# Softmax reciprocal broadcast in two DMAs per unit, and negated row maxima written straight into the transpose buffer

A Trainium2 kernel in raw Bass, reviewed for correctness before it was run.

## The reference

~~~python
import numpy as np
import jax
import jax.numpy as jnp
def _softmax(x, axis=-1):
    return jax.nn.softmax(x, axis=axis)
def _gelu(x):
    return jax.nn.gelu(x, approximate=True)
def _silu(x):
    return jax.nn.silu(x)
def _sigmoid(x):
    return jax.nn.sigmoid(x)
def _layernorm(x, axis=-1, eps=1e-05):
    m = jnp.mean(x, axis=axis, keepdims=True)
    v = jnp.var(x, axis=axis, keepdims=True)
    return (x - m) / jnp.sqrt(v + eps)
def _scatter_add(tgt, idx, src, axis=0):
    return tgt.at[idx].add(src)
def _segment_sum(src, seg, n):
    return jax.ops.segment_sum(src, seg, n)
kernel_name = 'mk_seq_preln_d1_jaxref_r8_549cf1'
def setup_inputs(seed: int=0):
    np.random.seed(seed)
    _w = jnp.asarray
    def _L0_attn_setup():
        import jax, jax.numpy as jnp
        import numpy as np
        EPS = 1e-05
        HEADS = 16
        DIM_HEAD = 64
        SCALE = DIM_HEAD ** (-0.5)
        def _layernorm(x, g, b):
            mu = jnp.mean(x, axis=-1, keepdims=True)
            var = jnp.var(x, axis=-1, keepdims=True)
            return (x - mu) * jax.lax.rsqrt(var + EPS) * g + b
        key = jax.random.key(seed)
        ks = jax.random.split(key, 4)
        b, n, dim = (2, 256, 128)
        inner = HEADS * DIM_HEAD
        x = jax.random.normal(ks[0], (b, n, dim), dtype=jnp.float32)
        Wq = jax.random.normal(ks[1], (dim, inner), dtype=jnp.float32) * dim ** (-0.5)
        Wkv = jax.random.normal(ks[2], (dim, 2 * DIM_HEAD), dtype=jnp.float32) * dim ** (-0.5)
        Wo = jax.random.normal(ks[3], (inner, dim), dtype=jnp.float32) * inner ** (-0.5)
        return {'x': x, 'ln1_g': jnp.ones((dim,), jnp.float32), 'ln1_b': jnp.zeros((dim,), jnp.float32), 'Wq': Wq, 'Wkv': Wkv, 'Wo': Wo, 'ln2_g': jnp.ones((dim,), jnp.float32), 'ln2_b': jnp.zeros((dim,), jnp.float32)}
    _L0_attn_in = _L0_attn_setup()
    def _L0_ffn_setup():
        import jax, jax.numpy as jnp
        import numpy as np
        H = 128
        F = 512
        E = 8
        TOP_K = 2
        B, S = (1, 256)
        key = jax.random.key(seed)
        k0, k1, k2, k3 = jax.random.split(key, 4)
        hidden_states = jax.random.normal(k0, (B, S, H), dtype=jnp.float32)
        gate_w = jax.random.normal(k1, (E, H), dtype=jnp.float32) * 0.02
        gate_up_w = jax.random.normal(k2, (E, 2 * F, H), dtype=jnp.float32) * 0.02
        down_w = jax.random.normal(k3, (E, H, F), dtype=jnp.float32) * 0.02
        return {'hidden_states': hidden_states, 'gate_w': gate_w, 'gate_up_w': gate_up_w, 'down_w': down_w}
    _L0_ffn_in = _L0_ffn_setup()
    _d = {'L0_attn_x': _L0_attn_in['x'], 'L0_attn_ln1_g': _L0_attn_in['ln1_g'], 'L0_attn_ln1_b': _L0_attn_in['ln1_b'], 'L0_attn_Wq': _L0_attn_in['Wq'], 'L0_attn_Wkv': _L0_attn_in['Wkv'], 'L0_attn_Wo': _L0_attn_in['Wo'], 'L0_attn_ln2_g': _L0_attn_in['ln2_g'], 'L0_attn_ln2_b': _L0_attn_in['ln2_b'], 'L0_ffn_gate_w': _L0_ffn_in['gate_w'], 'L0_ffn_gate_up_w': _L0_ffn_in['gate_up_w'], 'L0_ffn_down_w': _L0_ffn_in['down_w']}
    _x0 = _d['L0_attn_x']
    _d['L0_attn_x'] = jax.random.normal(jax.random.fold_in(jax.random.key(seed), 1), (4, 512, 128), dtype=_x0.dtype)
    del _x0
    return _d
def reference(L0_attn_x, L0_attn_ln1_g, L0_attn_ln1_b, L0_attn_Wq, L0_attn_Wkv, L0_attn_Wo, L0_attn_ln2_g, L0_attn_ln2_b, L0_ffn_gate_w, L0_ffn_gate_up_w, L0_ffn_down_w):
    def _L0_attn_ref(x, ln1_g, ln1_b, Wq, Wkv, Wo, ln2_g, ln2_b):
        import jax, jax.numpy as jnp
        import numpy as np
        EPS = 1e-05
        HEADS = 16
        DIM_HEAD = 64
        SCALE = DIM_HEAD ** (-0.5)
        def _layernorm(x, g, b):
            mu = jnp.mean(x, axis=-1, keepdims=True)
            var = jnp.var(x, axis=-1, keepdims=True)
            return (x - mu) * jax.lax.rsqrt(var + EPS) * g + b
        b, n, dim = x.shape
        xn = _layernorm(x, ln1_g, ln1_b)
        q = xn @ Wq
        kv = xn @ Wkv
        k, v = jnp.split(kv, 2, axis=-1)
        q = q.reshape(b, n, HEADS, DIM_HEAD).transpose(0, 2, 1, 3) * SCALE
        sim = jnp.einsum('bhid,bjd->bhij', q, k)
        attn = jax.nn.softmax(sim.astype(jnp.float32), axis=-1).astype(x.dtype)
        out = jnp.einsum('bhij,bjd->bhid', attn, v)
        out = out.transpose(0, 2, 1, 3).reshape(b, n, HEADS * DIM_HEAD)
        return _layernorm(out @ Wo, ln2_g, ln2_b)
    def _L0_ffn_ref(hidden_states, gate_w, gate_up_w, down_w):
        import jax, jax.numpy as jnp
        import numpy as np
        H = 128
        F = 512
        E = 8
        TOP_K = 2
        B, S = (1, 256)
        b, s, h = hidden_states.shape
        x = hidden_states.reshape(-1, h)
        router_logits = x @ gate_w.T
        probs = jax.nn.softmax(router_logits.astype(jnp.float32), axis=-1)
        topw, sel = jax.lax.top_k(probs, TOP_K)
        topw = topw / jnp.sum(topw, axis=-1, keepdims=True)
        topw = topw.astype(x.dtype)
        combine = jnp.sum(jax.nn.one_hot(sel, E, dtype=x.dtype) * topw[..., None], axis=1)
        gu = jnp.einsum('th,efh->etf', x, gate_up_w)
        gate, up = (gu[..., :F], gu[..., F:])
        hact = up * jax.nn.gelu(gate, approximate=False)
        expert_out = jnp.einsum('etf,ehf->eth', hact, down_w)
        out = jnp.einsum('eth,te->th', expert_out, combine)
        return out.reshape(b, s, h)
    x = L0_attn_x
    x = x + _L0_attn_ref(_layernorm(x, axis=-1), L0_attn_ln1_g, L0_attn_ln1_b, L0_attn_Wq, L0_attn_Wkv, L0_attn_Wo, L0_attn_ln2_g, L0_attn_ln2_b)
    x = x + _L0_ffn_ref(_layernorm(x, axis=-1), L0_ffn_gate_w, L0_ffn_gate_up_w, L0_ffn_down_w)
    return x
_drawn_inputs = setup_inputs
def setup_inputs(seed=0):
    import zlib
    import numpy as np
    out = dict(_drawn_inputs(seed))
    spreads = {'L0_attn_ln1_g': (1.0, 0.2),
     'L0_attn_ln1_b': (0.0, 0.1),
     'L0_attn_ln2_g': (1.0, 0.2),
     'L0_attn_ln2_b': (0.0, 0.1)}
    factors = {'L0_ffn_gate_w': 8.0, 'L0_ffn_gate_up_w': 8.0, 'L0_ffn_down_w': 8.0}
    for name, (base, spread) in spreads.items():
        noise = np.random.default_rng([zlib.crc32(name.encode()), seed]).standard_normal(out[name].shape)
        drawn = base * np.exp(spread * noise) if base else spread * noise
        out[name] = jnp.asarray(drawn.astype(out[name].dtype))
    for name, factor in factors.items():
        out[name] = (out[name] * factor).astype(out[name].dtype)
    return out
~~~

## The kernel before

This version passed the check below.

Parts that the change does not touch are left out, as marked.

~~~python
from contextlib import ExitStack
import concourse.bass as bass
from concourse import mybir
F32 = mybir.dt.float32
F32R = mybir.dt.float32r
U32 = mybir.dt.uint32
ALU = mybir.AluOpType
ACT = mybir.ActivationFunctionType
AX_X = mybir.AxisListType.X
P = 128
HEADS = 16
DH = 64
EPS = 1e-5
UH = 8
UP = UH // 2
JT = 4
TOP_K = 2
Q_SLOTS = 10
SUM_SLOTS = 6
RAW_SLOTS = 5
SPREAD = 32
def attention_schedule(units):
    slots, lead = UH * JT, MAX_LEAD
    placed = []
    def place(slot, order, kind, u, a):
        placed.append((slot, order, (kind, u, a)))
    for n, kind in enumerate(IN_STEPS):
        place(FIRST_V_AT if kind in ("V", "VC") else -1000 + n, 4, kind, 0, 0)
        for b in range(1, units // 2):
            place(2 * slots * (b - 1) + IN_AT[n] + (LATER if b == 1 else 0), 4, kind, b, 0)
    for b in range(units // 2 - 1):
        at, lag = (AFTER_AT, 2) if b < units // 2 - 2 else (LATE_AFTER_AT, 0.25)
        for n, kind in enumerate(AFTER_STEPS):
            place(2 * slots * (b + 1) + at[n], 4, kind, b, 0)
        for n in range(TOP_K * JT if b < units // 2 - 2 else EARLY_SENDS):
            place(2 * slots * (b + 1) + at[AFTER_STEPS.index("PLACE")] + lag * n, 4.5, "SEND", b, n)
    for pair in range(units * UP):
        u, p = divmod(pair, UP)
        at = (-30, -11, *FIRST_Q_AT)[pair] if pair < 4 else 8 * pair - 19 - lead
        place(at, 3, "Q", u, p)
        place(at + 1, 3, "QHI", u, p)
        place(-8 if pair == 1 else at + 1, 4, "QLO", u, p)
        for jt in range(JT):
            place(8 * pair + PV_AT[jt], 2, "PV", u, p * JT + jt)
        place(8 * pair + PV_AT[-1] + 1, 1, "RAW", u, p)
    for n in range(units * slots):
        u, a = divmod(n, slots)
        place(n, 0, "EXP", u, a)
        place(n - 15 if n < 12 else (n - 12) // 2 if n < 32 else n - 16 - lead, 1, "MAX", u, a)
    for n, (head, _) in enumerate(shifts(units)):
        place(FIRST_SHIFT_AT[n] if n < 2 else JT * head - lead + 1, 3, "SHIFT", n, 0)
    for u in range(units):
        after = slots * (u + 1)
        if u < units - 1:
            place(after + SUM_AT[0], 5, "SUM", u, 0)
            place(after + SUM_AT[1], 5, "SUM", u, 1)
            for n, kind in enumerate(RECIP_STEPS):
                place(after + RECIP_AT[n], 5, kind, u, 0)
            for c in range(UP):
                place(after + CAST_AT[c], 5, "CAST", u, c)
                place(after + NORM_AT[c], 5, "NORM", u, c)
                place(after + NORM_AT[c] + OUT_LAG, 5, "OUT", u, c)
        else:
            for c, at in enumerate(LAST_SUM_AT):
                place(after + at, 6, "SUM", u, c)
            for n, (kind, a) in enumerate(LAST_STEPS):
                place(after + LAST_SUM_AT[1] + 1, 9 + n, kind, u, a)
    return [step for _, _, step in sorted(placed, key=lambda entry: entry[:2])]
MAX_LEAD = 6
IN_STEPS = ("STAT0", "APPLY0", "XT", "XL", "K", "KL", "V", "VC")
IN_AT = (5, 14, 18, 18, 21, 22, 25, 26)
AFTER_AT = (29, 30, 33, 43, 51, 52, 54, 54, 55, 57, 58, 60, 63, 67, 69, 82, 84, 86, 88)
LATE_AFTER_AT = (29, 30, 33, 41, 45, 47, 48, 48, 49, 50, 52, 53, 54, 55, 56, 58, 59, 60, 61)
PV_AT = (6, 8, 9, 11)
NORM_AT = (14, 17, 19, 22)
OUT_LAG = 5
RECIP_STEPS = ("SUMS", "SPREAD", "RECIP", "GATHER")
RECIP_AT = (6, 6, 9, 9)
CAST_AT = (10.5, 10.5, 12, 12)
SUM_AT = (-7, 5)
LAST_SUM_AT = (-7, 4)
LAST_STEPS = (("SUMS", 0), ("SPREAD", 0), ("RECIP", 0), ("GATHER", 0), ("CAST", 0), ("CAST", 1), ("CAST", 2),
              ("CAST", 3), ("NORM", 0), ("NORM", 1), ("OUT", 0),
              ("NORM", 2), ("OUT", 1), ("NORM", 3), ("OUT", 2), ("OUT", 3))
FIRST_Q_AT = (-3, 3)
FIRST_SHIFT_AT = (-7.5, 2)
FIRST_V_AT = 5
LATER = 8
VECTOR_HEADS = (7,)
WQ_PAIRS = (0, 1, 2, 4, 8)
BUSY = {"start": 20, "K": 8, "MAX": 5, "V": 3, "rows": 1}
def shifts(units):
    return [(0, 2), (2, 2)] + [(head, 4) for head in range(4, units * UH, 4)]
EXPERTS = 8
SLOT = P
ROW = P + 2
NOWHERE = 1 << 20
LIST_TILES = (9, 8)
FIRST_TILES = sum(LIST_TILES)
RAW_TILES = 6
EARLY_ROWS = 2
OPEN = 3
EARLY_SENDS = 0
AFTER_STEPS = ("YT", "YSTAT", "YADD", "XSTAT", "XNORM", "X3T", "LOGIT", "CHOOSE0", "CHOOSE1", "CHOOSE2",
               "CHOOSE3", "CHOOSE4", "CHOOSE5", "RANK", "PLACE", "LIST0", "LIST1", "LIST2", "LIST3")
def kernel_body(nc, x, ln1_g, ln1_b, wq, wkv, wo, ln2_g, ln2_b, gate_wT, gate_upT, downT,
                              eye, head_rows, sum_rows, low_parts, lower, out):
    NB, S, D = x.shape
    T = NB * S
    TPB = S // P
    E = gate_wT.shape[1]
    F = gate_upT.shape[2] // 2
    FC = F // P
    UNITS = NB * HEADS // UH
    PAIRS = HEADS // 2
    SCALE = float(DH) ** -0.5
# ... lines 117 to 119 left out
    sorted_rows = nc.dram_tensor("sorted_rows", [(E + 1) * T, ROW], F32).ap()
    parts = nc.dram_tensor("parts", [TOP_K * T, P], F32).ap()
    recips = nc.dram_tensor("recips", [NB * HEADS // UH, UH * S], F32).ap()
    NT = (TOP_K * T + E * (SLOT - 1)) // SLOT
    REST = NT - FIRST_TILES
    JS = T // SLOT
    for count, batches in ((LIST_TILES[0], NB - 2), (FIRST_TILES, NB - 1)):
        assert count * SLOT < TOP_K * batches * S - E * (SLOT - 1) + SLOT
    LB = NB - 1
    FILLS = (E + 1) * T // S
# ... lines 130 to 133 left out
    with ExitStack() as whole:
        def sb(stack, name, shape, dt=F32):
            return stack.enter_context(nc.sbuf_tensor(name, shape, dt))
        def ps(stack, name, shape):
            return stack.enter_context(nc.psum_tensor(name, shape, F32))
        def sem(name):
            return whole.enter_context(nc.semaphore(name))
# ... lines 141 to 264 left out
        def ln_rsqrt(pool, twice=False):
# ... lines 266 to 272 left out
            link_pool(pool, nc.gpsimd.tensor_tensor(rstd[:, :], var_eps[:, :], minus_half[:, :], ALU.pow))
            nc.gpsimd.tensor_tensor(offset[:, :], neg_mean[:, :], rstd[:, :], ALU.mult).then_inc(ln_rstd, 1)
        def ln_apply(act, dst, src, tiles=range(TPB)):
            count["ln"] += 1
# ... lines 277 to 373 left out
        def last_norms(dve, kind, tiles, bank):
            def moments_of(tile):
# ... lines 376 to 380 left out
                link(dve, last)
                nc.vector.tensor_scalar(var_eps[:, :], moments[:, :, 1], EPS, None, ALU.add).then_inc(ln_stats, 1)
                count["ln_dve"] += 1
                link(dve, nc.vector.tensor_scalar(neg_mean[:, :], moments[:, :, 0], -1.0, None, ALU.mult))
# ... lines 385 to 490 left out
        def list_tiles(dve, kind, n):
# ... lines 492 to 507 left out
            if kind == "LIST1":
                link(dve, nc.vector.tensor_tensor(passed[:, 0:count, :], more_upto[:, :].unsqueeze(1).broadcast_to(links),
                                                  places[:, 0:count].unsqueeze(2).broadcast_to(links), ALU.is_le))
                link(dve, nc.vector.tensor_reduce(tile_e[:, 0:count], passed[:, 0:count, :], AX_X, ALU.add))
                if n:
                    link(dve, nc.vector.tensor_tensor(turned_from[:, :], begun[:, 1:E + 1], begun[:, 0:E], ALU.subtract))
                    link(dve, nc.vector.tensor_tensor(more[:, :], more[:, :], turned_from[:, :], ALU.subtract))
            if kind == "LIST2":
                link(dve, nc.vector.tensor_tensor(passed[:, 0:count, :], passed[:, 0:count, :],
                                                  more[:, :].unsqueeze(1).broadcast_to(links), ALU.mult))
                link(dve, nc.vector.tensor_reduce(tile_j[:, 0:count], passed[:, 0:count, :], AX_X, ALU.add))
                link(dve, nc.vector.tensor_tensor(tile_j[:, 0:count], places[:, 0:count], tile_j[:, 0:count], ALU.subtract))
                if n:
                    link(dve, nc.vector.tensor_tensor(tile_j[:, 0:count], tile_j[:, 0:count],
                                                      begun[:, 0:1].broadcast_to([P, count]), ALU.add))
                if not rest:
                    link(dve, nc.vector.tensor_tensor(begun[:, 0:E], begun[:, 0:E], taken[:, :], ALU.add))
            if kind == "LIST3":
                link(dve, nc.vector.tensor_scalar(tile_j[:, 0:count], tile_j[:, 0:count], float(JS - 1), float(SLOT), ALU.min,
                                                  ALU.mult))
                link(dve, nc.vector.scalar_tensor_tensor(out=tile_j[:, 0:count], in0=tile_e[:, 0:count], scalar=float(T),
                                                         in1=tile_j[:, 0:count], op0=ALU.mult, op1=ALU.add))
                link(dve, nc.vector.tensor_scalar(tile_e[:, 0:count], tile_e[:, 0:count], float(E - 1), None, ALU.min))
                at = slice(first, first + count)
                nc.vector.tensor_copy(tile_at[:, 0, at], tile_e[:, 0:count])
                nc.vector.tensor_copy(tile_at[:, 1, at], tile_j[:, 0:count]).then_inc(tiles_ready, 1)
# ... lines 534 to 536 left out
        def load_gate_up(sp, e):
            sp.dma_start(raw_w[:, e * 2 * F:(e + 1) * 2 * F], gate_upT[e]).then_inc(w_in[e], 16)
        def load_rows(sp, k, dst):
            at = sp.value_load(tile_at[0:1, 1, k:k + 1], min_val=0, max_val=(E + 1) * T - SLOT)
            sp.dma_start(dst, sorted_rows[bass.ds(at, SLOT), :]).then_inc(xs_in[tile_in(k)], 16)
        names = """wkv_in wq_in wo_in ones_set wkv_split wq_split
            x_turned xnT_sb xh_ready xl_ready k_mm kh_ready kl_ready v_mm v_ready
            q_mm q_hi q_lo q_top max_mm max_done mrow_ready score_mm exp_done
            pv_mm raw_ready prob_folded head_sum sum_mm recip_done ao_ready
            out_mm sums_copied spread_in recips_out""".split()
        (wkv_in, wq_in, wo_in, ones_set, wkv_split, wq_split,
         x_turned, xnT_sb, xh_ready, xl_ready, k_mm, kh_ready, kl_ready, v_mm, v_ready,
         q_mm, q_hi, q_lo, q_top, max_mm, max_done, mrow_ready, score_mm, exp_done,
         pv_mm, raw_ready, prob_folded, head_sum, sum_mm, recip_done, ao_ready,
         out_mm, sums_copied, spread_in, recips_out) = [sem(n) for n in names]
        over_sum_in = [sem(f"over_sum_in{c}") for c in range(UP)]
        def vector_sums(head):
            return head // UH == last_unit and head % UH in VECTOR_HEADS
        gpsimd_heads = [h for h in range(UNITS * UH) if not vector_sums(h)]
        vector_heads = [h for h in range(UNITS * UH) if vector_sums(h)]
        vec_sum = sem("vec_sum")
        def sums_done(eng, heads):
            eng.wait_ge(head_sum, sum(h < heads for h in gpsimd_heads))
            if any(h < heads for h in vector_heads):
                eng.wait_ge(vec_sum, sum(h < heads for h in vector_heads))
        def tail_vector(dve, kind, u, a):
            if kind == "RECIP":
                dve.wait_ge(spread_in, 32 * (u + 1))
                if u >= 1:
                    dve.wait_ge(recips_out, 16 * u)
                nc.vector.reciprocal(rinv[:, :], spread[:, :]).then_inc(recip_done, 1)
            if kind == "NORM":
                k = u * UP + a
                dve.wait_ge(over_sum_in[a], 16 * (u + 1))
                dve.wait_ge(raw_ready, k + 1)
                if k >= 2:
                    dve.wait_ge(out_mm, k - 1)
                nc.vector.tensor_tensor(ao[:, k % 2, :], over_sum[:, a, :], raw[:, k % RAW_SLOTS, :],
                                        ALU.mult).then_inc(ao_ready, 1)
        def tail_sync(sp, kind, u, a):
            if kind == "SPREAD":
                sp.wait_ge(sums_copied, u + 1)
                if u >= 1:
                    sp.wait_ge(recip_done, u)
                for half in range(2):
                    sp.dma_start(spread[half * P // 2:(half + 1) * P // 2, :],
                                 sums[half:P:32, :]).then_inc(spread_in, 16)
            if kind == "GATHER":
                sp.wait_ge(recip_done, u + 1)
                sp.dma_start(recips[u].rearrange("(p c) -> p c", c=SPREAD), rinv[:, :]).then_inc(recips_out, 16)
            if kind == "CAST":
                sp.wait_ge(recips_out, 16 * (u + 1))
                if u >= 1:
                    sp.wait_ge(ao_ready, (u - 1) * UP + a + 1)
                of_pair = recips[u, 2 * a * S:2 * (a + 1) * S].rearrange("(h q) -> h q", h=2)
                sp.dma_start(over_sum[:, a, :],
                             of_pair.unsqueeze(1).broadcast_to([2, DH, S])).then_inc(over_sum_in[a], 16)
        def tail_scalar(act, kind, u, a):
            if kind == "SUMS":
                act.wait_ge(sum_mm, 2 * (u + 1))
                if u >= 1:
                    act.wait_ge(spread_in, 32 * u)
                nc.scalar.activation(sums[:, :], sum_ps[:, :], ACT.Copy).then_inc(sums_copied, 1)
            if kind == "RAW":
                k = u * UP + a
                act.wait_ge(pv_mm, k + 1)
                if k >= RAW_SLOTS:
                    act.wait_ge(ao_ready, k - RAW_SLOTS + 1)
                nc.scalar.activation(raw[:, k % RAW_SLOTS, :], pv_ps[:, :], ACT.Copy).then_inc(raw_ready, 1)
            if kind == "OUT" and (u * UP + a) % PAIRS == PAIRS - 1:
                b = (u * UP + a) // PAIRS
                act.wait_ge(out_mm, PAIRS * (b + 1))
                if b >= 1:
# ... lines 610 to 613 left out
        def tail_tensor(pe, kind, u, a):
            b = u // 2
            if kind == "SUM":
# ... lines 617 to 620 left out
                for i in range(4):
                    last = nc.tensor.matmul(sum_ps[32 * i:32 * i + 32, :],
                                            sumsel[:, a, :],
                                            psums[:, (4 * k + i) % SUM_SLOTS, :],
                                            start=(a == 0), stop=(a == 1), skip_group_check=True)
                last.then_inc(sum_mm, 1)
            if kind == "OUT":
                k = u * UP + a
                c = k % PAIRS
                pe.wait_ge(ao_ready, k + 1)
                if k == 0:
                    pe.wait_ge(wo_in, 16)
                if c == 0 and b >= 1:
                    pe.wait_ge(y_ready, b)
                nc.tensor.matmul(y_ps[:, :], wof[:, c, :], ao[:, k % 2, :], start=c == 0,
                                 stop=c == PAIRS - 1).then_inc(out_mm, 1)
        last_pv = max(n for n, step in enumerate(steps) if step[0] == "PV")
        tail_steps = [step for step in steps[last_pv:] if step[0] in ("RAW", *RECIP_STEPS, "CAST", "NORM", "OUT")]
        assert all(step in tail_steps or step[0] in ("PV", "SUM") for step in steps[last_pv:])
        steps = [step for step in steps if step not in tail_steps]
        with ExitStack() as att:
            q_hl = sb(att, "q_hl", [P, Q_SLOTS, S], F32R)
            q_hm = sb(att, "q_hm", [P, Q_SLOTS, S], F32R)
            xh = sb(att, "xh", [P, 2, S], F32R)
            xl = sb(att, "xl", [P, 2, S], F32R)
            wqh = sb(att, "wqh", [P, HEADS * DH], F32R)
            wql = sb(att, "wql", [P, HEADS * DH], F32R)
            gcol = sb(att, "gcol", [P, 1])
            bcol = sb(att, "bcol", [P, 1])
            xn = x3
            xnT = z[:, :, :].rearrange("p t d -> p (t d)")
            khh = sb(att, "khh", [P, 2, S], F32R)
            kly = sb(att, "kly", [P, 2, S], F32R)
            v = sb(att, "v", [P, 2, TPB, DH])
            wkh = sb(att, "wkh", [P, P], F32R)
            wkl = sb(att, "wkl", [P, P], F32R)
            wvh = sb(att, "wvh", [P, DH], F32R)
            wvl = sb(att, "wvl", [P, DH], F32R)
            rowmax = sb(att, "rowmax", [P, 2, 4 * JT])
            less_max = sb(att, "less_max", [P, 2, 32], F32R)
            mrow = sb(att, "mrow", [32, 2, P], F32R)
            prob = sb(att, "prob", [P, 4, JT, S])
            fold = sb(att, "fold", [P, 2, S])
            blank = raw_w[:, 0:TPB * ROW].rearrange("p (t c) -> p t c", c=ROW)
            idle_rows = q_hm[:, Q_SLOTS - 1, :]
            wq_raw = prob[:, 0, 0:2, :].rearrange("p a s -> p (a s)")
            wk_raw = prob[:, 1, 0, 0:P]
            wv_raw = prob[:, 1, 0, P:P + DH]
            max_ps = ps(att, "max_ps", [P, 2, S])
            s_ps = ps(att, "s_ps", [P, 2, S])
            blank_set = sem("blank_set")
            mrow_in = [sem(f"mrow_in{n}") for n in range(2)]
            def rows_came(eng, n):
                eng.wait_ge(mrow_in[n % 2], 16 * sum(heads // 2 for _, heads in shift_heads[n % 2:n + 1:2]))
            def k_bank(b):
                return pv_ps if b == 0 else q_ps
            block = att.enter_context(nc.Block())
            @block.sync
            def _(sp):
                sp.dma_start(x1[:, 0:TPB, :], x_t[0]).then_inc(x1_in[0], 16)
                for dst, src in ((ident[:, :], eye), (gcol[:, :], ln1_g.rearrange("(p o) -> p o", o=1)),
                                 (bcol[:, :], ln1_b.rearrange("(p o) -> p o", o=1)),
                                 (sumsel[:, :, :], sum_rows)):
                    sp.dma_start(dst, src).then_inc(consts_in, 16)
                sp.dma_start(wk_raw[:, 0:DH], wkv[:, 0:DH]).then_inc(wkv_in, 16)
                sp.dma_start(wk_raw[:, DH:P], wkv[:, 0:DH]).then_inc(wkv_in, 16)
                sp.dma_start(wv_raw, wkv[:, DH:2 * DH]).then_inc(wkv_in, 16)
                sp.dma_start(wq_raw, wq).then_inc(wq_in, 16)
                sp.dma_start(wof[:, :, :], wo.rearrange("(c p) n -> p c n", p=P)).then_inc(wo_in, 16)
                for b in range(1, NB):
                    sp.dma_start(x1[:, b * TPB:(b + 1) * TPB, :], x_t[b]).then_inc(x1_in[b], 16)
                for dst, src in ((g2[:, :], ln2_g.partition_broadcast(P)), (b2[:, :], ln2_b.partition_broadcast(P)),
                                 (gw[:, :], gate_wT), (tri[:, :, :], lower)):
                    sp.dma_start(dst, src).then_inc(consts2_in, 16)
                for kind, u, a in steps:
                    tail_sync(sp, kind, u, a)
                    if kind == "SHIFT":
                        head, heads = shift_heads[u]
                        sp.wait_ge(mrow_ready, u + 1)
                        if head >= Q_SLOTS:
                            sp.wait_ge(score_mm, (head + heads - Q_SLOTS) * JT)
                        for h in range(0, heads, 2):
                            slot = (head + h) % Q_SLOTS
                            first = (head % 4 + h) * JT
                            sp.dma_start(q_hm[DH:DH + 1, slot:slot + 2, :].bitcast(F32),
                                         mrow[first:first + 2 * JT, u % 2, :].bitcast(F32)).then_inc(mrow_in[u % 2], 16)
                        if u == 0:
                            sp.wait_ge(blank_set, 1)
                        for n in range(4 * u, min(4 * u + 4, FILLS)):
                            sp.dma_start(sorted_rows[n * S:(n + 1) * S, :].rearrange("(p r) c -> p r c", r=TPB),
                                         blank[:, :, :]).then_inc(rows_filled, 16)
# ... lines 712 to 720 left out
            def _(pool):
# ... lines 722 to 724 left out
                def split(raw_ap, high, low, done):
                    link_pool(pool, nc.gpsimd.tensor_scalar(high, raw_ap, 1.0, 1.0, ALU.mult, ALU.mult))
                    nc.gpsimd.tensor_tensor(low, raw_ap, high.bitcast(F32), ALU.subtract).then_inc(done, 1)
                def set_constants(pool):
# ... lines 729 to 735 left out
                    nc.gpsimd.iota(bases[:, :], pattern=[[T, E]], base=0, channel_multiplier=0,
                                   allow_small_or_imprecise_dtypes=True)
                    nc.gpsimd.iota(steps_of[:, :, :], pattern=[[0, E], [SLOT, JS]], base=0,
                                   channel_multiplier=0, allow_small_or_imprecise_dtypes=True)
                    nc.gpsimd.memset(begun[:, :], 0.0)
                    nc.gpsimd.iota(places[:, :], pattern=[[1, REST]], base=0, channel_multiplier=0,
                                   allow_small_or_imprecise_dtypes=True).then_inc(consts_set, 1)
                for kind, u, a in steps:
                    if kind == "STAT0":
# ... lines 745 to 753 left out
                    if kind == "Q":
# ... lines 755 to 757 left out
                        nc.gpsimd.tensor_scalar(q_hm[0:DH, slots, :], q_hl[0:DH, slots, :].bitcast(F32),
                                                1.0, 1.0, ALU.mult, ALU.mult).then_inc(q_top, 1)
                        if k == 0:
                            set_constants(pool)
# ... lines 762 to 786 left out
            def _(dve):
                nc.vector.memset(kly[DH:DH + 1, :, :].bitcast(F32), 1.0).then_inc(ones_set, 1)
                link(dve, nc.vector.memset(less_max[:, :, :].bitcast(F32), 0.0))
                for kind, u, a in steps:
# ... lines 791 to 794 left out
                    if (kind, u) == ("APPLY0", 0):
                        dve.wait_ge(ln_rstd, 1)
                        for t in range(TPB // 2, TPB):
                            last = nc.vector.tensor_scalar(xn[:, t, :], x1[:, t, :], neg_mean[:, t:t + 1],
                                                           rstd[:, t:t + 1], ALU.add, ALU.mult)
                        last.then_inc(xn_ready, 1)
                    if kind == "XT":
# ... lines 802 to 804 left out
                        else:
                            dve.wait_ge(xh_ready, b)
                            dve.wait_ge(xl_ready, b)
                        nc.vector.tensor_scalar(xnT[:, :], q_ps[:, :], gcol[:, :], bcol[:, :], ALU.mult,
                                                ALU.add).then_inc(xnT_sb, 1)
                    if kind == "XL" and b == 0:
# ... lines 811 to 813 left out
                    if kind == "KL":
                        dve.wait_ge(kh_ready, b + 1)
                        nc.vector.tensor_tensor(kly[0:DH, b % 2, :], k_bank(b)[0:DH, :],
                                                khh[0:DH, b % 2, :].bitcast(F32),
                                                ALU.subtract).then_inc(kl_ready, 1)
                    if kind == "QLO":
                        for hd in range(2):
                            h = 2 * (u * UP + a) + hd
                            dve.wait_ge(q_hi, h + 1)
                            nc.vector.tensor_tensor(q_hl[DH:P, h % Q_SLOTS, :], q_ps[DH * hd:DH * hd + DH, :],
                                                    q_hl[0:DH, h % Q_SLOTS, :].bitcast(F32),
                                                    ALU.subtract).then_inc(q_lo, 1)
                    if kind == "MAX":
                        k = u * UH * JT + a
                        head, it = divmod(k, JT)
                        group, i = divmod(head, 4)
                        dve.wait_ge(max_mm, k + 1)
                        col = i * JT + it
                        if i == 0 and it == 0 and group >= 2:
                            dve.wait_ge(mrow_ready, group)
                        nc.vector.tensor_reduce(rowmax[:, group % 2, col:col + 1], max_ps[:, k % 2, :], AX_X,
                                                ALU.max).then_inc(max_done, 1)
                    if kind == "SHIFT":
                        head, heads = shift_heads[u]
                        group, i = divmod(head, 4)
                        cols = slice(i * JT, (i + heads) * JT)
                        dve.wait_ge(max_done, (head + heads) * JT)
                        if u >= 2:
                            rows_came(dve, u - 2)
                        link(dve, nc.vector.tensor_scalar(less_max[:, u % 2, cols], rowmax[:, group % 2, cols], -1.0, None,
                                                          ALU.mult))
                        for n in range(P // 32):
                            part = slice(32 * n, 32 * n + 32)
                            last = nc.vector.transpose(mrow[:, u % 2, part].bitcast(F32),
                                                       less_max[part, u % 2, :].bitcast(F32))
                        last.then_inc(mrow_ready, 1)
                    if kind == "EXP" and a % JT >= 1 and vector_sums(u * UH + a // JT):
                        head, jt = u * UH + a // JT, a % JT
                        total = psums[:, head % SUM_SLOTS, :]
                        if jt == 1:
                            dve.wait_ge(sum_mm, (head - SUM_SLOTS) // 4 + 1)
                        dve.wait_ge(exp_done, head * JT + jt + 1)
                        added = nc.vector.tensor_tensor(total, prob[:, head % 4, 0, :] if jt == 1 else total,
                                                        prob[:, head % 4, jt, :], ALU.add)
                        if jt < JT - 1:
                            link(dve, added)
                        else:
                            added.then_inc(vec_sum, 1)
                    tail_vector(dve, kind, u, a)
                    if kind in AFTER_STEPS:
                        after_vector(dve, kind, b, q_ps)
            @block.scalar
            def _(act):
                for kind, u, a in steps:
# ... lines 868 to 881 left out
                    if kind == "VC":
                        act.wait_ge(v_mm, b + 1)
                        nc.scalar.activation(v[:, b % 2, :, :], q_ps[:, 0:TPB * DH].rearrange("p (t d) -> p t d", d=DH),
                                             ACT.Copy).then_inc(v_ready, 1)
                    if kind == "QHI":
                        k = u * UP + a
                        act.wait_ge(q_mm, k + 1)
                        if 2 * k >= Q_SLOTS:
# ... lines 890 to 912 left out
            def _(pe):
# ... lines 914 to 929 left out
                for kind, u, a in steps:
# ... lines 931 to 942 left out
                    if kind == "K":
# ... lines 944 to 946 left out
                        product(k_bank(u)[:, :], wkh[:, :], wkl[:, :], xh[:, u % 2, :], xl[:, u % 2, :],
                                True, True).then_inc(k_mm, 1)
                    if kind == "V":
                        for t in range(TPB):
# ... lines 951 to 954 left out
                    if kind == "Q":
# ... lines 956 to 961 left out
                        product(q_ps[:, :], wqh[:, wcols], wql[:, wcols], xh[:, b % 2, :], xl[:, b % 2, :],
                                True, True).then_inc(q_mm, 1)
                    if kind == "MAX":
                        i, it = divmod(a, JT)
# ... lines 966 to 970 left out
                        if k >= 2:
                            pe.wait_ge(max_done, k - 1)
                        nc.tensor.matmul(max_ps[:, k % 2, :], q_hl[:, k // JT % Q_SLOTS, it * P:(it + 1) * P],
                                         khh[:, b % 2, :], start=True, stop=True).then_inc(max_mm, 1)
                    if kind == "EXP":
                        k = u * UH * JT + a
# ... lines 977 to 984 left out
                        if a % (2 * JT) == 0:
                            pe.wait_ge(q_top, u * UP + i // 2 + 1)
                        if k >= 2:
                            pe.wait_ge(exp_done, k - 1)
# ... lines 989 to 992 left out
                        nc.tensor.matmul(s_ps[:, k % 2, :], kly[0:DH + 1, b % 2, keys],
                                         q_hm[0:DH + 1, slot, :],
                                         start=False, stop=True).then_inc(score_mm, 1)
                    if kind == "PV":
                        pair, jt = divmod(a, JT)
# ... lines 998 to 1017 left out
        with ExitStack() as moe:
            GU, DN = 2 * F, FC * P
# ... lines 1020 to 1022 left out
            EOW = 16
# ... lines 1024 to 1050 left out
            BETWEEN = {"YT": 3, "YSTAT": 3, "YADD": 4, "XSTAT": 4, "XNORM": 5, "X3T": 6, "LOGIT": 6, "CHOOSE0": 6, "CHOOSE1": 7,
                       "CHOOSE2": 7, "CHOOSE3": 8, "CHOOSE4": 8, "RANK": 9, "CHOOSE5": 9, "PLACE": 9, "LIST0": 10, "LIST1": 11,
                       "LIST2": 11, "LIST3": 12}
            SEND_AT = 9
            ROW_SENDS = range(SEND_AT, SEND_AT + TOP_K * TPB * 2 // 3 + 1)
            assert SEND_AT >= BETWEEN["PLACE"] and EOW >= TOP_K * TPB + 4
            BEHIND = ("LOGIT",)
# ... lines 1058 to 1069 left out
            VECTOR_LOW = 3
            def low_gate_up(eng, e, done):
                eng.wait_ge(wh_ready, e + 1)
                cols = slice(e * GU, (e + 1) * GU)
                eng.tensor_tensor(wl[:, cols], raw_w[:, cols], wh[:, cols].bitcast(F32), ALU.subtract).then_inc(done, 1)
            def low_gate_up_pieces(pool, e):
                pool.wait_ge(wh_ready, e + 1)
                for n in range(2):
                    cols = slice(e * GU + n * F, e * GU + (n + 1) * F)
                    nc.gpsimd.tensor_tensor(wl[:, cols], raw_w[:, cols], wh[:, cols].bitcast(F32),
                                            ALU.subtract).then_inc(wl_pool, 1)
                    pool.wait_ge(wl_pool, 2 * (e - VECTOR_LOW) + n + 1)
            def sent(eng, k):
                eng.wait_ge(parts_sent[k % EOW], 16 * (k // EOW + 1))
            block2 = moe.enter_context(nc.Block())
            @block2.sync
            def _(sp):
                def load_down(e):
                    sp.dma_start(wd[:, e * DN:(e + 1) * DN].rearrange("p (c n) -> p c n", n=P),
                                 downT[e].rearrange("(c p) n -> p c n", p=P)).then_inc(wd_in, 16)
                tail_sync(sp, "SPREAD", last_unit, 0)
                load_down(0)
                load_down(1)
                load_rows(sp, EARLY_ROWS, rows(EARLY_ROWS))
                tail_sync(sp, "GATHER", last_unit, 0)
                for e in range(2, E):
                    load_down(e)
                for c in range(UP):
                    tail_sync(sp, "CAST", last_unit, c)
                for k in range(EARLY_ROWS + 1, LIST_TILES[0]):
                    load_rows(sp, k, rows(k))
                for n, batches in ((1, NB - 1), (2, NB)):
                    first = sum(LIST_TILES[:n])
                    sp.wait_ge(tiles_ready, n + 1)
                    sp.wait_ge(rows_sent, 16 * TOP_K * TPB * batches)
                    for k in range(first, first + LIST_TILES[n] if n == 1 else NT):
                        load_rows(sp, k, rows(k))
                for k in range(NT - EOW, NT):
                    sent(sp, k)
                for b in range(NB):
                    for n in range(TOP_K):
                        sp.dma_start(part_in[:, b, n, :, :], parts[n * T + b * S:n * T + (b + 1) * S, :].rearrange(
                            "(p t) d -> p t d", t=TPB)).then_inc(parts_in[b], 16)
                for b in range(NB):
# ... lines 1114 to 1117 left out
            def _(pool):
                def send(k):
                    pool.wait_ge(eow_ready, k + 1)
                    nc.gpsimd.indirect_dma_start(
                        out=parts, out_offset=bass.IndirectOffsetOnAxis(ap=rows(k)[:, P + 1:P + 2].bitcast(U32), axis=0),
                        in_=eow[:, k % EOW, :], in_offset=None, bounds_check=TOP_K * T - 1,
                        oob_is_err=False).then_inc(parts_sent[k % EOW], 16)
                for i in range(EARLY_SENDS, TOP_K * TPB):
# ... lines 1126 to 1139 left out
            def _(dve):
# ... lines 1141 to 1146 left out
                def hidden(k):
# ... lines 1148 to 1151 left out
                    nc.vector.tensor_tensor(ha[:, k % 2, :], up_ps[:, k % 2, :], gl[:, k % 2, :],
                                            ALU.mult).then_inc(ha_ready, 1)
                def weigh(k):
                    dve.wait_ge(down_mm, k + 1)
                    if k >= EOW:
                        sent(dve, k - EOW)
                    nc.vector.tensor_scalar(eow[:, k % EOW, :], down_ps[:, :], rows(k)[:, P:P + 1], None,
                                            ALU.mult).then_inc(eow_ready, 1)
                tail_vector(dve, "RECIP", last_unit, 0)
                low_gate_up(dve, 0, wl_ready)
# ... lines 1162 to 1233 left out
            def _(pe):
                def turn_in(k):
                    if k == 0:
                        pe.wait_ge(raw_ready, UNITS * UP)
                    elif k <= RAW_TILES:
                        pe.wait_ge(xeh_ready, k)
# ... lines 1240 to 1347 left out
def kernel(**inputs):
# ... lines 1349 to 1365 left out
    for name, a in data.items():
        arrays[f"in_{name}"] = a
        args.append(nc.dram_tensor(f"in_{name}", a.shape, _mybir.dt.from_np(a.dtype), kind="ExternalInput").ap())
    out = nc.dram_tensor("out_0", data["x"].shape, F32, kind="ExternalOutput").ap()
# ... lines 1370 to 1373 left out
~~~

## The change

The attention phase should spend fewer instructions on softmax bookkeeping. The reciprocal row sums of a unit are now spread over `over_sum` by two DMAs, one per 64-partition half and each covering all four head pairs, counted on one semaphore. The row-max reduction negates its result and writes it directly into `less_max`, so the `rowmax` buffer and the separate multiply by -1 in every SHIFT step disappear.

~~~diff
--- before.py
+++ after.py
@@ -55,10 +55,10 @@
             place(after + SUM_AT[0], 5, "SUM", u, 0)
             place(after + SUM_AT[1], 5, "SUM", u, 1)
             for n, kind in enumerate(RECIP_STEPS):
                 place(after + RECIP_AT[n], 5, kind, u, 0)
+            place(after + CAST_AT, 5, "CAST", u, 0)
             for c in range(UP):
-                place(after + CAST_AT[c], 5, "CAST", u, c)
                 place(after + NORM_AT[c], 5, "NORM", u, c)
                 place(after + NORM_AT[c] + OUT_LAG, 5, "OUT", u, c)
         else:
             for c, at in enumerate(LAST_SUM_AT):
@@ -75,13 +75,12 @@
 NORM_AT = (14, 17, 19, 22)
 OUT_LAG = 5
 RECIP_STEPS = ("SUMS", "SPREAD", "RECIP", "GATHER")
 RECIP_AT = (6, 6, 9, 9)
-CAST_AT = (10.5, 10.5, 12, 12)
+CAST_AT = 10.5
 SUM_AT = (-7, 5)
 LAST_SUM_AT = (-7, 4)
-LAST_STEPS = (("SUMS", 0), ("SPREAD", 0), ("RECIP", 0), ("GATHER", 0), ("CAST", 0), ("CAST", 1), ("CAST", 2),
-              ("CAST", 3), ("NORM", 0), ("NORM", 1), ("OUT", 0),
+LAST_STEPS = (("SUMS", 0), ("SPREAD", 0), ("RECIP", 0), ("GATHER", 0), ("CAST", 0), ("NORM", 0), ("NORM", 1), ("OUT", 0),
               ("NORM", 2), ("OUT", 1), ("NORM", 3), ("OUT", 2), ("OUT", 3))
 FIRST_Q_AT = (-3, 3)
 FIRST_SHIFT_AT = (-7.5, 2)
 FIRST_V_AT = 5
@@ -548,9 +547,9 @@
          x_turned, xnT_sb, xh_ready, xl_ready, k_mm, kh_ready, kl_ready, v_mm, v_ready,
          q_mm, q_hi, q_lo, q_top, max_mm, max_done, mrow_ready, score_mm, exp_done,
          pv_mm, raw_ready, prob_folded, head_sum, sum_mm, recip_done, ao_ready,
          out_mm, sums_copied, spread_in, recips_out) = [sem(n) for n in names]
-        over_sum_in = [sem(f"over_sum_in{c}") for c in range(UP)]
+        over_sum_in = sem("over_sum_in")
         def vector_sums(head):
             return head // UH == last_unit and head % UH in VECTOR_HEADS
         gpsimd_heads = [h for h in range(UNITS * UH) if not vector_sums(h)]
         vector_heads = [h for h in range(UNITS * UH) if vector_sums(h)]
@@ -566,15 +565,15 @@
                     dve.wait_ge(recips_out, 16 * u)
                 nc.vector.reciprocal(rinv[:, :], spread[:, :]).then_inc(recip_done, 1)
             if kind == "NORM":
                 k = u * UP + a
-                dve.wait_ge(over_sum_in[a], 16 * (u + 1))
+                dve.wait_ge(over_sum_in, 32 * (u + 1))
                 dve.wait_ge(raw_ready, k + 1)
                 if k >= 2:
                     dve.wait_ge(out_mm, k - 1)
                 nc.vector.tensor_tensor(ao[:, k % 2, :], over_sum[:, a, :], raw[:, k % RAW_SLOTS, :],
                                         ALU.mult).then_inc(ao_ready, 1)
-        def tail_sync(sp, kind, u, a):
+        def tail_sync(sp, kind, u):
             if kind == "SPREAD":
                 sp.wait_ge(sums_copied, u + 1)
                 if u >= 1:
                     sp.wait_ge(recip_done, u)
@@ -586,12 +585,13 @@
                 sp.dma_start(recips[u].rearrange("(p c) -> p c", c=SPREAD), rinv[:, :]).then_inc(recips_out, 16)
             if kind == "CAST":
                 sp.wait_ge(recips_out, 16 * (u + 1))
                 if u >= 1:
-                    sp.wait_ge(ao_ready, (u - 1) * UP + a + 1)
-                of_pair = recips[u, 2 * a * S:2 * (a + 1) * S].rearrange("(h q) -> h q", h=2)
-                sp.dma_start(over_sum[:, a, :],
-                             of_pair.unsqueeze(1).broadcast_to([2, DH, S])).then_inc(over_sum_in[a], 16)
+                    sp.wait_ge(ao_ready, u * UP)
+                of_heads = recips[u].rearrange("(c h q) -> h c q", h=2, q=S)
+                for hd in range(2):
+                    sp.dma_start(over_sum[DH * hd:DH * hd + DH, :, :],
+                                 of_heads[hd].unsqueeze(0).broadcast_to([DH, UP, S])).then_inc(over_sum_in, 16)
         def tail_scalar(act, kind, u, a):
             if kind == "SUMS":
                 act.wait_ge(sum_mm, 2 * (u + 1))
                 if u >= 1:
@@ -655,9 +655,8 @@
             wkh = sb(att, "wkh", [P, P], F32R)
             wkl = sb(att, "wkl", [P, P], F32R)
             wvh = sb(att, "wvh", [P, DH], F32R)
             wvl = sb(att, "wvl", [P, DH], F32R)
-            rowmax = sb(att, "rowmax", [P, 2, 4 * JT])
             less_max = sb(att, "less_max", [P, 2, 32], F32R)
             mrow = sb(att, "mrow", [32, 2, P], F32R)
             prob = sb(att, "prob", [P, 4, JT, S])
             fold = sb(att, "fold", [P, 2, S])
@@ -692,9 +691,9 @@
                 for dst, src in ((g2[:, :], ln2_g.partition_broadcast(P)), (b2[:, :], ln2_b.partition_broadcast(P)),
                                  (gw[:, :], gate_wT), (tri[:, :, :], lower)):
                     sp.dma_start(dst, src).then_inc(consts2_in, 16)
                 for kind, u, a in steps:
-                    tail_sync(sp, kind, u, a)
+                    tail_sync(sp, kind, u)
                     if kind == "SHIFT":
                         head, heads = shift_heads[u]
                         sp.wait_ge(mrow_ready, u + 1)
                         if head >= Q_SLOTS:
@@ -830,23 +829,20 @@
                         dve.wait_ge(max_mm, k + 1)
                         col = i * JT + it
                         if i == 0 and it == 0 and group >= 2:
                             dve.wait_ge(mrow_ready, group)
-                        nc.vector.tensor_reduce(rowmax[:, group % 2, col:col + 1], max_ps[:, k % 2, :], AX_X,
-                                                ALU.max).then_inc(max_done, 1)
+                        nc.vector.tensor_reduce(less_max[:, group % 2, col:col + 1], max_ps[:, k % 2, :], AX_X,
+                                                ALU.max, negate=True).then_inc(max_done, 1)
                     if kind == "SHIFT":
                         head, heads = shift_heads[u]
-                        group, i = divmod(head, 4)
-                        cols = slice(i * JT, (i + heads) * JT)
+                        group = head // 4
                         dve.wait_ge(max_done, (head + heads) * JT)
                         if u >= 2:
                             rows_came(dve, u - 2)
-                        link(dve, nc.vector.tensor_scalar(less_max[:, u % 2, cols], rowmax[:, group % 2, cols], -1.0, None,
-                                                          ALU.mult))
                         for n in range(P // 32):
                             part = slice(32 * n, 32 * n + 32)
                             last = nc.vector.transpose(mrow[:, u % 2, part].bitcast(F32),
-                                                       less_max[part, u % 2, :].bitcast(F32))
+                                                       less_max[part, group % 2, :].bitcast(F32))
                         last.then_inc(mrow_ready, 1)
                     if kind == "EXP" and a % JT >= 1 and vector_sums(u * UH + a // JT):
                         head, jt = u * UH + a // JT, a % JT
                         total = psums[:, head % SUM_SLOTS, :]
@@ -1086,17 +1082,16 @@
             def _(sp):
                 def load_down(e):
                     sp.dma_start(wd[:, e * DN:(e + 1) * DN].rearrange("p (c n) -> p c n", n=P),
                                  downT[e].rearrange("(c p) n -> p c n", p=P)).then_inc(wd_in, 16)
-                tail_sync(sp, "SPREAD", last_unit, 0)
+                tail_sync(sp, "SPREAD", last_unit)
                 load_down(0)
                 load_down(1)
                 load_rows(sp, EARLY_ROWS, rows(EARLY_ROWS))
-                tail_sync(sp, "GATHER", last_unit, 0)
+                tail_sync(sp, "GATHER", last_unit)
                 for e in range(2, E):
                     load_down(e)
-                for c in range(UP):
-                    tail_sync(sp, "CAST", last_unit, c)
+                tail_sync(sp, "CAST", last_unit)
                 for k in range(EARLY_ROWS + 1, LIST_TILES[0]):
                     load_rows(sp, k, rows(k))
                 for n, batches in ((1, NB - 1), (2, NB)):
                     first = sum(LIST_TILES[:n])
~~~

## The check

The check is the build for the chip, then a run in the instruction-level simulator with its race detector on. The run must end, and the outputs must be finite and agree with the reference within bounds. The ways it can end:

A. it passes
B. a data race: two accesses to the same memory (SBUF, PSUM or DRAM) that nothing orders, a PSUM bank conflict among them
C. a semaphore race: a wait that different increments can meet, or an increment or clear that is not ordered with a wait and can change what the wait sees
D. deadlock or hang: instructions wait on each other for ever, whether the build finds the cycle, the simulator stops, or the run times out
E. NaN or inf turns up in an output or on the way
F. wrong values: finite, but they differ from the reference by more than the check allows
G. a read of memory that was never written or still holds another tile's data, or an access out of bounds
H. the build refuses the kernel: no space, an operand or instruction that the hardware rules do not allow, or a check of the builder such as low-precision accumulation
I. the chip stops the program with an error

## The review, before the run

**CAST layout.** `recips[u]` is flat in head*S + q, with head = 2c + h. `rearrange("(c h q) -> h c q", h=2, q=S)` gives `of_heads[hd]` of shape [4, 512]. It is broadcast over 64 partitions into `over_sum[DH * hd:DH * hd + DH, :, :]`. The old form put pair a, head h at partitions 64h and up, slot a, so the addresses are the same.

**CAST counts.** Two DMAs of 16 make 32 per unit, and NORM waits `over_sum_in, 32 * (u + 1)`. CAST of u+1 starts only after `ao_ready >= (u + 1) * UP`, which means every NORM of unit u has finished. No increment of a later unit can satisfy an earlier wait. The same `ao_ready` wait protects `over_sum` from being overwritten too early. The DRAM read follows `recips_out, 16 * (u + 1)`.

**CAST deadlock.** CAST u sits at slot 32(u+1)+10.5. The last NORM it needs, of unit u-1, sits at 32u+22, which is earlier. For the last unit, NORM(6,3) is at 246 and the last PV at 259, so that NORM runs in the first block. `tail_sync` loses its argument at all the calls shown. `LAST_STEPS` and the tail filter agree on the single ("CAST", 7, 0).

**less_max slots.** MAX writes slot `group % 2`, columns 0..15. SHIFT transposes the same slot, while `mrow` keeps `u % 2`. SHIFT 0 and 1 both read slot 0, and SHIFT n≥2 reads the slot of group n-1. The DMA takes rows `(head % 4 + h) * JT`, so rows 0..7 for SHIFT 0 and 8..15 for SHIFT 1. Those hold the right heads.

**Uninitialised columns.** Columns 16..31, and columns 8..15 at SHIFT 0, come from the linked memset. No NaN arises.

**Read after write.** SHIFT waits `max_done, (head + heads) * JT`, and every reduction increments it. MAX 0..7 lie at slots -15..-8 and SHIFT 0 at -7.5. MAX 8 lies at -7, so no unawaited write precedes the read. MAX 16 and 17 precede SHIFT 1 but write slot 1.

**Reuse from group 2 on.** `dve.wait_ge(mrow_ready, group)` now guards the transposes' reads. Group g needs shift g-1 finished, which gives count g. MAX 32 (slot 10) follows SHIFT 1 (slot 2), and MAX 48 (slot 26) follows SHIFT 2 (slot 11). The wait can always be met.

**Least trusted place.** SHIFT 0's four transposes read all 32 columns of `less_max[part, 0, :]`. MAX 8 comes next on the Vector engine and writes column 8 of the same slot. It waits only for `max_mm` ≥ 9, and the guard does not apply because group is 0.

The old code had no such overlap, since MAX wrote `rowmax` and the linked multiply had already read it. The values cannot suffer: rows 8..15 of that transpose are never sent. What remains is a write after a read on one in-order engine, with no semaphore between. The Trainium skill's VectorE page reports stale data for same-engine read-after-write, which is the opposite hazard. It also says the next operation normally does not start until the pipeline empties. A detector that demands a semaphore even here would report a race.

**Operands.** `less_max` is F32R, as it was for the old multiply's output, so any rounding is unchanged. A max reduction accumulates no rounding error, though a builder check keyed on output dtype could object to F32R. If `negate=True` negates the result, it gives -max, equal to the old product.

**Space.** Dropping `rowmax` frees 128 bytes per partition and moves later buffers by that much. Alignment holds.

Chances: A 52%, B 32%, C 1%, D 2%, E 1%, F 3%, G 1%, H 7%, I 1%.

Forecast: A

## The result

The version failed with a data race.

~~~text
RaceCondition: Single-core race (core 0)
WRITE(less_max) without proper synchronization with prior op READ(less_max) which is DVE instruction #28, but this WRITE is only synchronized with DVE instructions through #26.
Prior Instruction I-971 : DVE StreamTranspose wait:S[max_done]>=8 out=[dt.float32@mrow_set:[[256, 32], [1, 32]]] in=[dt.float32@less_max_set:[[64, 32], [1, 32]]] 
Current Instruction I-976 : DVE TensorReduce wait:S[max_mm]>=9 out=[dt.float32r@less_max_set+8:[[64, 128], [1, 1]]] in=[dt.float32@max_ps_set:[[1024, 128], [1, 512]]] op=AluOpType.max axis=AxisListType.X negate=True  update:S[max_done]++1
~~~

## The repair

A later version passed the same check. Against the failing version:

~~~diff
--- before.py
+++ after.py
@@ -824,18 +824,20 @@
                                                     ALU.subtract).then_inc(q_lo, 1)
                     if kind == "MAX":
                         k = u * UH * JT + a
                         head, it = divmod(k, JT)
                         group, i = divmod(head, 4)
                         dve.wait_ge(max_mm, k + 1)
                         col = i * JT + it
                         if i == 0 and it == 0 and group >= 2:
                             dve.wait_ge(mrow_ready, group)
+                        if head == 2 and it == 0:
+                            dve.wait_ge(mrow_ready, 1)
                         nc.vector.tensor_reduce(less_max[:, group % 2, col:col + 1], max_ps[:, k % 2, :], AX_X,
                                                 ALU.max, negate=True).then_inc(max_done, 1)
                     if kind == "SHIFT":
                         head, heads = shift_heads[u]
                         group = head // 4
                         dve.wait_ge(max_done, (head + heads) * JT)
                         if u >= 2:
                             rows_came(dve, u - 2)
                         for n in range(P // 32):
~~~

## Why

**The fault.** The change makes MAX write straight into the buffer that SHIFT transposes:

`nc.vector.tensor_reduce(less_max[:, group % 2, col:col + 1], max_ps[:, k % 2, :], AX_X,`

SHIFT now reads `less_max[part, group % 2, :]`, all 32 columns of the slot, whichever heads it serves.

Group 0 is the only group served by two shifts, because `shifts` begins with `[(0, 2), (2, 2)]`. SHIFT 0 runs when heads 0 and 1 are reduced, and heads 2 and 3 are then written into the same slot.

**The order of events.** MAX 0 to 7 sit at slots -15 to -8, SHIFT 0 at -7.5 and MAX 8 at -7. For MAX 8, `divmod(8, JT)` gives head 2, tile 0, and `col = i * JT + it` gives 8.

The tool's write matches: it waits `S[max_mm]>=9` and lands at `less_max_set+8`, column 8 of slot 0 on 128 partitions. Its read waits `S[max_done]>=8`, which is (0 + 2) * 4, so it belongs to SHIFT 0. It covers `[[64, 32], [1, 32]]` with no offset from `less_max_set`, so it is the first transpose, on partitions 0 to 31 and columns 0 to 31. The two share column 8 on those partitions.

**What is missing.** The transposes signal only through `last.then_inc(mrow_ready, 1)`. MAX 8 waits for `max_mm`, and the guard on `mrow_ready` applies only for `group >= 2`. On the TensorE side, the printed wait before that matmul is `pe.wait_ge(max_done, k - 1)`, which is 7 and reaches only MAX 6. Vector program order alone separates read from write, and the detector does not count that as synchronisation.

**The number 26.** If the first transpose is #28, the printed order before it is QLO for head 3 (#27), QLO for head 2 (#26) and MAX 7 (#25). The matmul for MAX 8 reads `q_hl` of head 2, so a wait on that QLO would give exactly 26. The waits are among left-out lines, so this is an inference.

**The earlier version.** MAX 8 wrote column 8 of `rowmax`, while SHIFT 0's multiply read only columns 0 to 7 of it. The transposes read `less_max`, which MAX did not touch.

**The repair.** Two lines do everything:

`if head == 2 and it == 0:`
`dve.wait_ge(mrow_ready, 1)`

The count reaches 1 when SHIFT 0's last transpose finishes. MAX 9 to 15 follow on the same engine behind the same wait. SHIFT 0 precedes MAX 8 in Vector order, so the wait can be met. This is a real ordering, and nothing in the checker was relaxed.

Other slots needed nothing. After the memset, slot 1 is first written by MAX 16 and is not read before SHIFT 2. From group 2 on, the existing guard covers reuse, and each such group has a single shift after all its reductions.

**Not involved.** The two-DMA CAST, the single `over_sum_in` semaphore, the shorter `tail_sync` signature and `negate=True` all stayed in the version that passed. The removal of `rowmax` stayed too, but it is what brought MAX's write and the transposes' read into one buffer, so it needed the added wait.

**Not settled.** The runs do not show what values the unordered version would have produced.

## On a chip

Wrong output is unlikely: whichever value the transpose reads from column 8 goes to row 8 of `mrow`, SHIFT 0 sends only rows 0 to 7, and SHIFT 1 transposes the slot again before it sends rows 8 to 15. That rests on the kernel's code. The Trainium skill's VectorE page measures stale data for a same-engine read after write and does not settle a write after a read, and no run above shows what the silicon does with this pair.

## The review in hindsight

The review named the exact pair. It listed SHIFT 0's transposes reading all 32 columns of slot 0, MAX 8 writing column 8 next, and the guard skipping group 0. It then forecast A, giving B 32%.

The sentence "What remains is a write after a read on one in-order engine, with no semaphore between." was correct, and so was the remark that a detector demanding a semaphore even here would report a race. The step that went wrong was to rank A above B all the same. The review argued that the value is never sent and that the engine runs in order. Both points concern harm on the chip. The check runs a race detector, and the question was whether it accepts program order within one engine.

The printed code pointed to the answer. `mrow_ready` is raised by Vector transposes, yet Vector itself waits on it in MAX: `dve.wait_ge(mrow_ready, group)`. The review had just described that wait as guarding the transposes' reads, which is this same hazard, a Vector write after a Vector read, two groups later. The many `link(dve, ...)` calls between dependent Vector instructions point the same way. A kernel that pays for such waits elsewhere, and lacks one where a new overlap appears, should have moved the forecast to B.

The rest held: the CAST layout and counts, the absence of deadlock, and the operand checks survived into the passing version.

## What to carry to other kernels

When a staging buffer is removed and a producer writes directly into the consumer's buffer, list again every read of that buffer at its full extent, including columns whose values are thrown away. Here the race detector reported a write after a read although both instructions were on the in-order Vector engine, so look for a semaphore between such a pair too. Check the irregular first trips separately: a guard written for steady-state reuse (`group >= 2`) does not cover a first group that is consumed in two parts.
